# A change to a kernel

A Trainium2 kernel in raw Bass. Each change is traced through the code before it is run; then its result is given, and at the end why.

## The inputs

From the reference program:

~~~python
kernel_name = 'mk_adaln_d1_jaxref_r4_9f3fa3'
~~~

The reference program's inputs, by name, type and shape:

~~~text
L0_attn_x: float32 [1, 4096, 256]
L0_attn_mem: float32 [64, 256]
L0_attn_wq: float32 [256, 256]
L0_attn_wk: float32 [256, 256]
L0_attn_wv: float32 [256, 256]
L0_attn_wo: float32 [256, 256]
L0_attn_w1: float32 [1024, 256]
L0_attn_b1: float32 [1024]
L0_attn_w2: float32 [256, 1024]
L0_attn_b2: float32 [256]
L0_attn_lin1: float32 [256, 256]
L0_attn_lin2: float32 [256, 256]
L0_attn_alpha: float32 []
L0_attn_theta: float32 []
L0_ffn_wg: float32 [64, 256]
L0_ffn_shared_w1: float32 [1536, 256]
L0_ffn_shared_w2: float32 [256, 768]
L0_ffn_expert_w1: float32 [64, 1536, 256]
L0_ffn_expert_w2: float32 [64, 256, 768]
L0_c: float32 [1, 256]
L0_wmod: float32 [256, 1536]
~~~

## The kernel

This version passes the check below. Parts that the changes do not touch are left out, as marked.

~~~python
from contextlib import ExitStack
import concourse.bass as bass
from concourse import mybir
F32 = mybir.dt.float32
F32R = mybir.dt.float32r
BF16 = mybir.dt.bfloat16
I32 = mybir.dt.int32
U32 = mybir.dt.uint32
ALU = mybir.AluOpType
ACT = mybir.ActivationFunctionType
AX = mybir.AxisListType.X
P = 128
# ... lines 13 to 19 left out
TOKENS = 4096
TILES = TOKENS // P
CH = 512
TPC = CH // P
CHUNKS = TOKENS // CH
E = 64
TOPK = 8
FFN = 768
FC = FFN // P
CAP = 160
# ... lines 30 to 46 left out
def mm_split(nc, out, w, x, first, last):
    pairs = ((w[0], x[0]), (w[0], x[1]), (w[1], x[0]))
    for i, (a, b) in enumerate(pairs):
        ins = nc.tensor.matmul(out, a, b, start=first and i == 0, stop=last and i == 2, skip_group_check=True)
# ... lines 51 to 90 left out
def memory_stage(nc, T, buf, psum, S):
    with ExitStack() as ctx:
# ... lines 93 to 162 left out
        def bank(b, n=CH):
            return psum[b][:, 0:n]
        def mm(out, lhsT, rhs, first, last):
            return nc.tensor.matmul(out, lhsT, rhs, start=first, stop=last, skip_group_check=True)
# ... lines 167 to 176 left out
        def _(sp):
# ... lines 178 to 196 left out
            load_chunks(range(3, CHUNKS))
            sp.wait_ge(S("stats"), CHUNKS)
# ... lines 199 to 243 left out
        def _(pool):
# ... lines 245 to 292 left out
            def body(n, p, more):
# ... lines 294 to 304 left out
                if more:
# ... lines 306 to 333 left out
        def _(act):
# ... lines 335 to 360 left out
            def body(n, p, more):
# ... lines 362 to 399 left out
                if more:
# ... lines 401 to 432 left out
        def _(dve):
# ... lines 434 to 471 left out
            def deviations():
                dve.wait_ge(S("stats"), CHUNKS)
# ... lines 474 to 521 left out
            def body(n, p, mask, loads):
# ... lines 523 to 550 left out
                if not known(n, 1):
                    statistics(range(6, CHUNKS))
                    deviations()
                if loads is not None:
# ... lines 555 to 577 left out
                if loads is not None:
# ... lines 579 to 638 left out
        def _(pe):
# ... lines 640 to 674 left out
            def gradient(m, p, tail=False):
# ... lines 676 to 678 left out
                for j in range(4):
                    if j == 0:
                        pe.wait_ge(S("probT_lo" if tail else "v"), m + 1 if tail else n + 1)
                    elif j > 1 and not tail:
# ... lines 683 to 687 left out
                for j in range(4, 8):
                    if j < 6 and not tail:
# ... lines 690 to 703 left out
            def body(n, p, more):
# ... lines 705 to 752 left out
                if more:
# ... lines 754 to 790 left out
            gradient(LAST, 0, tail=True)
# ... lines 792 to 805 left out
def token_stage(nc, T, buf, psum, S):
    with ExitStack() as ctx:
# ... lines 808 to 815 left out
        s2T = split("s2T", [P, FC, D])
        before = sb("before", [P, P], BF16)
# ... lines 818 to 835 left out
        hm = sb("hm", [P, TPC, D])
# ... lines 837 to 858 left out
        def bank(b, n=CH):
            return psum[b][:, 0:n]
        def mm(out, lhsT, rhs, first, last):
            return nc.tensor.matmul(out, lhsT, rhs, start=first, stop=last, skip_group_check=True)
# ... lines 863 to 870 left out
        gT, sil, gTs = hidden, [hidden[:, FC + p, :] for p in range(2)], h2
        x2_last, hm_last = xT, swaT
        s2_raw = hidden[:, 0:FC // 2, :].rearrange("p j n -> p (j n)")
# ... lines 874 to 883 left out
        def _(sp):
# ... lines 885 to 889 left out
            def load_swaT(c):
                wait_past(sp, S("parts"), c)
                sp.dma_start(swaT[:], swaT_tiles[:, tiles(c), :]).then_inc(S("swaT_in"), 16)
            def load(c):
                wait_past(sp, S("x2"), c)
                sp.dma_start(x[:], x_rows[:, tiles(c), :]).then_inc(S("x_in"), 16)
            def store(c):
                sp.wait_ge(S("base"), 2 * c)
                sp.dma_start(out_rows[:, tiles(c - 1), :], base[:]).then_inc(S("base_out"), 16)
            load_xT(0)
            sp.dma_start(s1_raw, T["s1T"].rearrange("p k n -> p (k n)")).then_inc(S("s1_in"), 16)
            load_swaT(0)
            sp.dma_start(linT[:], T["linT"]).then_inc(S("lin_in"), 16)
            sp.dma_start(wgT[:], T["wgT"]).then_inc(S("wg_in"), 16)
            load(0)
            load_xT(1)
            sp.wait_ge(S("h2_low"), 4)
            sp.dma_start(s2_raw, T["s2T"].rearrange("p k n -> p (k n)")).then_inc(S("s2_in"), 16)
            load_xT(2)
            load_swaT(1)
            load(1)
            with sp.Fori(1, CHUNKS - 2) as c:
                load_xT(c + 2)
                load_swaT(c + 1)
                store(c)
                load(c + 1)
            load_swaT(CHUNKS - 1)
            store(CHUNKS - 2)
            load(CHUNKS - 1)
            store(CHUNKS - 1)
            sp.wait_ge(S("gT_low"), CHUNKS * FC)
            sp.dma_start(buf["early"][:, 0:DC * 2 * FFN], T["e1T"][0].rearrange("p k f -> p (k f)"))\
              .then_inc(S("w1_first"), 16)
            store(CHUNKS)
            sp.wait_ge(S("base_out"), 16 * CHUNKS)
            sp.wait_ge(S("w1_first"), 16)
        @block.gpsimd
        def _(pool):
            pool.memset(before[:], 1.0)
            pool.memset(every[:], 1.0)
            pool.memset(carry[:], 0.0).then_inc(S("set"), 1)
            pool.wait_ge(S("set"), 1)
            pool.affine_select(out=before[:], in_=before[:], compare_op=ALU.is_gt, fill=0.0, base=0,
                               pattern=[[1, P]], channel_multiplier=-1)
            pool.iota(slot_base[:], pattern=[[CAP, E]], base=1, channel_multiplier=0,
                      allow_small_or_imprecise_dtypes=True)
            pool.iota(token[:], pattern=[[P, TPC]], base=0, channel_multiplier=1).then_inc(S("route_const"), 1)
            def scatter(c):
                pool.wait_ge(S("index"), c)
                for t in range(TPC):
                    wait_apart(pool, S("row_part"), (c - 1) * TPC + t + 1, S("passed_pool"))
                    pool.tensor_copy(row[:, t % 2, :, D + 1:D + 2].bitcast(I32),
                                     token[:, t:t + 1].unsqueeze(1).to_broadcast([P, TOPK, 1])).then_inc(S("row"), 1)
                    wait_apart(pool, S("row"), (c - 1) * TPC + t + 1, S("passed_pool"))
                    for k in range(TOPK):
                        pool.indirect_dma_start(
                            out=T["slots"], out_offset=bass.IndirectOffsetOnAxis(ap=index[:, t, k:k + 1], axis=0),
                            in_=row[:, t % 2, k, :], in_offset=None,
                            bounds_check=last_slot, oob_is_err=False).then_inc(S(f"row_out{t % 2}"), 16)
                pool.tensor_scalar(token[:], token[:], float(CH), None, ALU.add).then_inc(S("token"), 1)
                pool.wait_ge(S("token"), c)
            last_slot = pool.to_reg(E * CAP - 1)
            scatter(1)
            with pool.Fori(2, CHUNKS + 1) as c:
                scatter(c)
            pool.wait_ge(S("row_out0"), CHUNKS * TPC // 2 * TOPK * 16)
            pool.wait_ge(S("row_out1"), CHUNKS * TPC // 2 * TOPK * 16)
        @block.scalar
        def _(act):
            def late(c):
                for g in range(2):
                    act.wait_ge(S("hT_mm"), 2 * c - 1 + g)
                    act.copy(hT[:, :, g * D:(g + 1) * D],
                             bank(g).rearrange("p (k t) -> p k t", k=DC)).then_inc(S("hT"), 1)
                act.wait_ge(S("hT"), 2 * c)
                act.copy(flat(hTs[0][:]), flat(hT[:])).then_inc(S("hT_high"), 1)
                act.wait_ge(S("lg"), c)
                act.activation(gate[:], lg[:], ACT.Exp).then_inc(S("gate_exp"), 1)
            def late_row(c, t, hm):
                act.wait_ge(S("w8"), (c - 1) * TPC + t + 1)
# ... lines 970 to 976 stand in the diff
                for j in range(FC):
                    act.wait_ge(S("sh_mm"), (c - 1) * 2 * FC + 2 * j + 1)
                    wait_past(act, S("gT"), (c - 1) * FC + max(j - 1, 0))
                    act.activation(sil[j % 2], bank(BANK_SH[2 * j]), ACT.Silu).then_inc(S("sil"), 1)
                    if j > 0:
                        high(j - 1)
# ... lines 983 to 988 stand in the diff
                act.wait_ge(S("xT_in"), 16 * (c + 1))
                wait_past(act, S("z_mm"), c * HC)
                act.copy(xTs[0][:], xT[:]).then_inc(S("xT_high"), 1)
            def body(c, after, more):
                for j in range(HC + 1):
                    if j < HC:
                        act.wait_ge(S("z_mm"), c * HC + j + 1)
                        wait_past(act, S("so_mm"), 2 * (c - 1))
                        act.activation(hidden[:, j, :], bank(BANK_Z[j]), ACT.Silu, bias=b1c[:, j:j + 1])\
                           .then_inc(S("h2"), 1)
                    if j > 0:
                        act.wait_ge(S("h2"), c * HC + j)
                        wait_past(act, S("om_mm"), 2 * c)
                        act.copy(h2[0][:, j - 1, :], hidden[:, j - 1, :]).then_inc(S("h2_high"), 1)
                if after:
                    late(c)
                if not after:
                    act.wait_ge(S("s1_in"), 16)
                    act.copy(flat(s1T[0][:]), s1_raw).then_inc(S("s1_high"), 1)
                if more:
                    x_high(c + 1)
                for g, (dst, banks) in enumerate(((g1, (5, 6)), (g2, (7, 0)))):
                    for m in range(DC):
                        act.wait_ge(S("lin_mm"), c * 4 + 2 * g + m + 1)
                        wait_past(act, S("mT_mm"), 2 * c)
                        if g == 1:
                            wait_past(act, S("base_out"), (c - 1) * 16)
# ... lines 1016 to 1022 stand in the diff
            act.copy(flat(s2T[0][:]), s2_raw).then_inc(S("s2_high"), 1)
            act.wait_ge(S("s2_low"), 1)
            body(1, True, True)
# ... lines 1026 to 1032 stand in the diff
            dve.wait_ge(S("route_const"), 1)
            def low(out, raw, high):
                return dve.tensor_tensor(out, raw, high.bitcast(F32), ALU.subtract)
            def x_low(c):
                dve.wait_ge(S("xT_high"), c + 1)
                low(xTs[1][:], xT[:], xTs[0][:]).then_inc(S("xT_low"), 1)
            def h2_low(c):
                for g in range(4):
                    dve.wait_ge(S("h2_high"), c * HC + 2 * g + 2)
                    part = slice(2 * g, 2 * g + 2)
                    low(flat(h2[1][:, part, :]), flat(hidden[:, part, :]), flat(h2[0][:, part, :]))\
                        .then_inc(S("h2_low"), 1)
            def route(c):
                lp = bank(2, TPC * E).rearrange("p (t e) -> p t e", t=TPC)
                dve.wait_ge(S("gate_mm"), c)
                dve.tensor_reduce(lmax[:], lp, AX, ALU.max).then_inc(S("lmax"), 1)
                dve.wait_ge(S("lmax"), c)
                dve.tensor_tensor(lg[:], lp, wide(lmax[:], E), ALU.subtract).then_inc(S("lg"), 1)
                dve.wait_ge(S("hT_high"), c)
                low(flat(hTs[1][:]), flat(hT[:]), flat(hTs[0][:])).then_inc(S("hT_low"), 1)
                dve.wait_ge(S("gate_exp"), c)
                dve.tensor_reduce(gsum[:], gate[:], AX, ALU.add).then_inc(S("gsum"), 1)
                dve.wait_ge(S("gsum"), c)
                dve.reciprocal(grec[:], gsum[:]).then_inc(S("grec"), 1)
                dve.wait_ge(S("grec"), c)
                dve.tensor_tensor(gate[:], gate[:], wide(grec[:], E), ALU.mult).then_inc(S("gate"), 1)
                wait_apart(dve, S("gate"), c, S("passed_dve"))
                for t in range(TPC):
                    ins = dve.max(top[:, t, :], gate[:, t, :])
                ins.then_inc(S("top"), 1)
                wait_apart(dve, S("top"), c, S("passed_dve"))
                for t in range(TPC):
                    dve.match_replace(out=rest[:, t, :], in_to_replace=top[:, t, :], in_values=gate[:, t, :],
                                      imm_value=-1.0)
                dve.tensor_reduce(wsum[:], top[:], AX, ALU.add).then_inc(S("rest"), 1)
                dve.wait_ge(S("rest"), c)
                dve.tensor_scalar(wsum[:], wsum[:], F32_EPS, None, ALU.max)
                dve.tensor_scalar(chosen_b[:], rest[:], 0.0, None, ALU.is_lt)
                dve.tensor_scalar(chosen[:], rest[:], 0.0, None, ALU.is_lt).then_inc(S("chosen"), 1)
                dve.wait_ge(S("chosen"), c)
                dve.reciprocal(wrec[:], wsum[:]).then_inc(S("wrec"), 1)
                dve.wait_ge(S("wrec"), c)
                dve.tensor_tensor(gate[:], gate[:], wide(wrec[:], E), ALU.mult).then_inc(S("weight"), 1)
            def slots_of(c):
                dve.wait_ge(S("rank_mm"), c)
                for t in range(TPC):
                    wait_past(dve, S("carry"), (c - 1) * TPC + t)
                    dve.tensor_tensor(rank[:, t, :], psum[1][:, D + t * E:D + (t + 1) * E], carry[:], ALU.add)\
                       .then_inc(S("rank"), 1)
                    dve.wait_ge(S("rank"), (c - 1) * TPC + t + 1)
                    dve.tensor_tensor(carry[:], carry[:], psum[1][:, t * E:(t + 1) * E], ALU.add)\
                       .then_inc(S("carry"), 1)
                dve.scalar_tensor_tensor(out=fits[:], in0=rank[:], scalar=float(CAP), in1=chosen[:],
                                         op0=ALU.is_lt, op1=ALU.mult)
                dve.tensor_tensor(slot[:], rank[:], slot_base[:].unsqueeze(1).to_broadcast([P, TPC, E]), ALU.add)\
                   .then_inc(S("fits"), 1)
                dve.wait_ge(S("fits"), c)
                dve.tensor_tensor(slot[:], slot[:], fits[:], ALU.mult).then_inc(S("slot"), 1)
                wait_apart(dve, S("slot"), c, S("passed_dve"))
                for t in range(TPC):
                    ins = dve.max(slot8[:, t, :], slot[:, t, :])
                ins.then_inc(S("slot8"), 1)
                dve.wait_ge(S("slot8"), c)
                dve.tensor_scalar(off[:], slot8[:], 1.0, float(OFF_LIST), ALU.is_lt, ALU.mult).then_inc(S("off"), 1)
                dve.wait_ge(S("off"), c)
                wait_past(dve, S("row_out0"), (c - 1) * 2 * TOPK * 16)
                wait_past(dve, S("row_out1"), (c - 1) * 2 * TOPK * 16)
                dve.scalar_tensor_tensor(out=index[:], in0=slot8[:], scalar=-1.0, in1=off[:], op0=ALU.add,
                                         op1=ALU.add).then_inc(S("index"), 1)
            def weights_of(c, t):
                if t == 0:
                    dve.wait_ge(S("weight"), c)
                    wait_past(dve, S("row_part"), (c - 1) * TPC)
                wait_past(dve, S("w8"), (c - 1) * TPC + t)
                for k in range(TOPK):
                    ins = dve.scalar_tensor_tensor(out=picked[:, k, :], in0=slot[:, t, :],
                                                   scalar=slot8[:, t, k:k + 1], in1=gate[:, t, :],
                                                   op0=ALU.is_equal, op1=ALU.mult, accum_out=w8[:, t, k:k + 1])
                ins.then_inc(S("w8"), 1)
            def merge(c):
# ... lines 1113 to 1118 left out
            def gT_low(c, j):
                dve.wait_ge(S("gT_high"), (c - 1) * FC + j + 1)
                low(gTs[1][:, j, :], gT[:, j, :], gTs[0][:, j, :]).then_inc(S("gT_low"), 1)
            def shared(c, weights):
                for j in range(FC):
                    if j in weights:
                        weights_of(c, j)
                    dve.wait_ge(S("sil"), (c - 1) * FC + j + 1)
                    dve.wait_ge(S("sh_mm"), (c - 1) * 2 * FC + 2 * j + 2)
                    wait_past(dve, S("so_mm"), (c - 1) * 2)
                    dve.tensor_tensor(gT[:, j, :], bank(BANK_SH[2 * j + 1]), sil[j % 2], ALU.mult)\
                       .then_inc(S("gT"), 1)
                    if j > 0:
                        gT_low(c, j - 1)
                gT_low(c, FC - 1)
            def base_rows(c, merges, x2):
                dve.wait_ge(S("merged"), merges)
                for g in range(2):
                    dve.wait_ge(S("so_mm"), 2 * c - 1 + g)
                    wait_past(dve, S("base_out"), (c - 1) * 16)
                    dve.tensor_tensor(base[:, 2 * g:2 * g + 2, :], bank(6 + g).rearrange("p (t d) -> p t d", t=2),
                                      mod[:, 5, :].unsqueeze(1).to_broadcast([P, 2, D]), ALU.mult)\
                       .then_inc(S("base_raw"), 1)
                    dve.wait_ge(S("base_raw"), 2 * c - 1 + g)
                    dve.tensor_tensor(base[:, 2 * g:2 * g + 2, :], base[:, 2 * g:2 * g + 2, :],
                                      x2[:, 2 * g:2 * g + 2, :], ALU.add).then_inc(S("base"), 1)
            def residual(c, x2, hm, last):
                dve.wait_ge(S("x_in"), 16 * (c + 1))
                for g in range(2):
                    dve.wait_ge(S("mT_mm"), 2 * c + g + 1)
                    if g == 0 and not last:
                        wait_past(dve, S("base"), 2 * c)
                    dve.tensor_tensor(x2[:, 2 * g:2 * g + 2, :], bank(2 + g).rearrange("p (t d) -> p t d", t=2),
                                      mod[:, 2, :].unsqueeze(1).to_broadcast([P, 2, D]), ALU.mult)\
                       .then_inc(S("x2_raw"), 1)
                dve.wait_ge(S("x2_raw"), 2 * c + 2)
                dve.tensor_tensor(x2[:], x2[:], x[:], ALU.add).then_inc(S("x2"), 1)
                dve.wait_ge(S("x2"), c + 1)
                for t in range(TPC):
                    ins = dve.bn_stats(stats[:, t, :], x2[:, t, :])
                ins.then_inc(S("stats"), 1)
                wait_apart(dve, S("stats"), c + 1, S("passed_dve"))
                for t in range(TPC):
                    ins = dve.bn_aggr(moments[:, t, :], stats[:, t, :])
                ins.then_inc(S("moments"), 1)
                dve.wait_ge(S("moments"), c + 1)
                inverse_sqrt(dve, S("rstd"), c, rstd[:], moments[:, :, 1], half[:])
                if not last:
                    wait_past(dve, S("hT_mm"), 2 * c)
                    wait_past(dve, S("row_part"), c * TPC)
                for t in range(TPC):
                    ins = dve.tensor_scalar(hm[:, t, :], x2[:, t, :], moments[:, t, 0:1], rstd[:, t:t + 1],
                                            ALU.subtract, ALU.mult)
                ins.then_inc(S("hn"), 1)
                dve.wait_ge(S("hn"), c + 1)
                dve.tensor_tensor(hm[:], hm[:], rows_of(mod[:, 4, :]), ALU.mult).then_inc(S("hscaled"), 1)
                dve.wait_ge(S("hscaled"), c + 1)
                dve.tensor_tensor(hm[:], hm[:], rows_of(mod[:, 3, :]), ALU.add).then_inc(S("hm"), 1)
            def body(c, after, more):
                h2_low(c)
                if after:
                    route(c)
                for m in range(DC):
                    dve.wait_ge(S("om_mm"), 2 * c + m + 1)
                    wait_past(dve, S("parts"), c)
                    dve.tensor_scalar(block_of(om, m), by_tile(bank(3 + m)), b2c[:, m:m + 1], None, ALU.add)\
                       .then_inc(S("om"), 1)
                if after:
                    slots_of(c)
                if after and more:
                    shared(c, range(TPC))
                elif after:
                    weights_of(c, 0)
                else:
                    dve.wait_ge(S("s1_high"), 1)
                    low(flat(s1T[1][:]), s1_raw, flat(s1T[0][:])).then_inc(S("s1_low"), 1)
                merge(c)
                if not after:
                    dve.wait_ge(S("s2_high"), 1)
                    low(flat(s2T[1][:]), s2_raw, flat(s2T[0][:])).then_inc(S("s2_low"), 1)
                if more:
                    x_low(c + 1)
                if more:
                    if after:
                        base_rows(c, c + 1, x2)
                    residual(c, x2, hm, False)
                else:
# ... lines 1206 to 1211 stand in the diff
            body(1, True, True)
# ... lines 1213 to 1219 stand in the diff
        @block.tensor
        def _(pe):
            def turn(out, src):
                return nc.tensor.transpose(out, src, ident[:])
            def turn_rows(c, hm):
                pe.wait_ge(S("hm"), c)
                for g in range(2):
                    for b in range(4):
                        k, t = b // 2, 2 * g + b % 2
                        ins = turn(psum[g][:, b * P:(b + 1) * P], hm[:, t, k * P:(k + 1) * P])
                    ins.then_inc(S("hT_mm"), 1)
            def gates(c):
                pe.wait_ge(S("hT"), 2 * c)
                for t in range(TPC):
                    for k in range(DC):
                        ins = mm(psum[2][:, t * E:(t + 1) * E], hT[:, k, t * P:(t + 1) * P], wgT[:, k, :],
                                 k == 0, k == DC - 1)
                ins.then_inc(S("gate_mm"), 1)
            def ranks(c):
                pe.wait_ge(S("chosen"), c)
# ... lines 1240 to 1246 stand in the diff
                        pe.wait_ge(S("x2_raw"), 2 * c + i + 1)
# ... lines 1248 to 1253 stand in the diff
                        if i in (3, 4, 5, 6):
                            pe.wait_ge(S("gated"), 4 * c + i - 2)
                    if i == 7:
                        pe.wait_ge(S("carry"), c * TPC)
                    if i >= 8:
                        pe.wait_ge(S("gT"), (c - 1) * FC + (i - 8) // 2 + 1)
                    col = (FC + j if part == 0 else j) * P
                    for k in range(DC):
# ... lines 1262 to 1267 stand in the diff
                            if g == 0 and t == 0:
                                pe.wait_ge(S("gT_low"), (c - 1) * FC + max(k, 2) + 1)
                            ins = mm_split(nc, psum[6 + g][:, t * D:(t + 1) * D],
                                           cut(gTs, slice(None), k, slice((2 * g + t) * P, (2 * g + t + 1) * P)),
                                           cut(s2T, slice(None), k, slice(None)), k == 0, k == FC - 1)
                    ins.then_inc(S("so_mm"), 1)
            def gate_of_attention(c, m):
                for k in range(DC):
                    ins = mm(bank(5 + m), linT[:, 0, k, m * P:(m + 1) * P], block_of(swaT, k), k == 0, k == DC - 1)
                ins.then_inc(S("lin_mm"), 1)
            def body(c, after, last=False):
                pe.wait_ge(S("xT_low"), c + 1)
                for j in range(HC):
                    if j in (2, 3):
                        wait_past(pe, S("x2_raw"), 2 * c - 3 + j)
                    if j == 6 and after:
                        wait_past(pe, S("base_raw"), 2 * c - 2)
                    for k in range(DC):
                        ins = mm_split(nc, bank(BANK_Z[j]), cut(w1T, slice(None), k, slice(j * P, (j + 1) * P)),
                                       [block_of(a, k) for a in xTs], k == 0, k == DC - 1)
                    ins.then_inc(S("z_mm"), 1)
                if not after:
                    pe.wait_ge(S("lin_in"), 16)
                pe.wait_ge(S("swaT_in"), 16 * (c + 1))
                pe.wait_ge(S("h2"), c * HC + 6)
                gate_of_attention(c, 0)
                if after:
                    turn_rows(c, hm)
                pe.wait_ge(S("h2"), c * HC + 7)
                gate_of_attention(c, 1)
                if after:
                    gates(c)
                pe.wait_ge(S("h2"), c * HC + 5)
                for m in range(DC):
                    for k in range(HC):
                        if m == 0 and k % 2 == 0:
                            pe.wait_ge(S("h2_low"), c * 4 + k // 2 + 1)
                        ins = mm_split(nc, bank(3 + m), cut(w2T, slice(None), k, slice(m * P, (m + 1) * P)),
                                       cut(h2, slice(None), k, slice(None)), k == 0, k == HC - 1)
                    ins.then_inc(S("om_mm"), 1)
                if after:
                    ranks(c)
                for k in range(DC):
                    pe.wait_ge(S("om"), 2 * c + k + 1)
                    for m in range(DC):
                        ins = mm(bank((7, 0)[m]), linT[:, 1, k, m * P:(m + 1) * P], block_of(om, k), k == 0, k == DC - 1)
# ... lines 1314 to 1320 stand in the diff
                for g in range(2):
                    for b in range(4):
                        t, k = 2 * g + b // 2, b % 2
# ... lines 1324 to 1330 stand in the diff
            pe.wait_ge(S("s2_low"), 1)
            body(1, True)
# ... lines 1333 to 1342 stand in the diff
            return ctx.enter_context(nc.sbuf_tensor("c_" + name, shape, dt))
        mod, ident = buf["mod"], buf["ident"]
        w1 = [buf["early"][:, 0:DC * 2 * FFN].rearrange("p (k f) -> p k f", k=DC), sb("w1_1", [P, DC, 2 * FFN])]
        w2 = [sb(f"w2_{p}", [P, FC, D]) for p in range(2)]
        xa = [sb(f"xa{q}", [P, ROW]) for q in range(4)]
        xb = [sb(f"xb{q}", [CAP_B, ROW]) for q in range(4)]
        xT = [sb(f"xT{p}", [P, DC, CAP]) for p in range(2)]
        sil = sb("sil", [P, FC, CAP])
        gT = [sb(f"gT{p}", [P, FC, CAP]) for p in range(2)]
        yT = sb("yT", [P, DC, CAP])
        ya = sb("ya", [P, D])
        yb = sb("yb", [CAP_B, D])
        H = FC // 2
        Y_BANK = (5, 7)
        def mm(out, lhsT, rhs, first, last):
            return nc.tensor.matmul(out, lhsT, rhs, start=first, stop=last, skip_group_check=True)
        def experts(eng, step):
            for n in range(4):
                step(n, n, 1, n // 2 + 1)
            with eng.Fori(1, E // 4) as i:
                for q in range(4):
                    step(i * 4 + q, q, i + 1, i * 2 + q // 2 + 1)
        block = ctx.enter_context(nc.Block())
        @block.sync
        def _(sp):
            def load_w2(n, p):
                wait_past(sp, S("y_mm"), n - 1)
                sp.dma_start(w2[p][:], T["e2T"][bass.ds(n, 1)].rearrange("a p k f -> p (a k) f"))\
                  .then_inc(S(f"w2_in{p}"), 16)
            def step(n, q, rows_in, weights_in):
                p = q % 2
                wait_past(sp, S("added"), (n - 3) * 32)
                sp.dma_start(xa[q][:], T["slots"][bass.ds(n * CAP, P), :]).then_inc(S(f"x_in{q}"), 16)
                sp.dma_start(xb[q][:], T["slots"][bass.ds(n * CAP + P, CAP_B), :]).then_inc(S(f"x_in{q}"), 16)
                if not isinstance(n, int) or n >= 1:
                    wait_past(sp, S("h_mm"), (n - 1) * 4)
                    sp.dma_start(w1[p][:], T["e1T"][bass.ds(n, 1)].rearrange("a p k f -> p (a k) f"))\
                      .then_inc(S(f"w1_in{p}"), 16)
                if not isinstance(n, int) or n >= 1:
                    load_w2(n - 1, 1 - p)
            experts(sp, step)
            load_w2(E - 1, 1)
        @block.scalar
        def _(act):
            def y_cols(n):
                for m in range(DC):
                    act.wait_ge(S("y_mm"), n + 1)
                    wait_past(act, S("yR_mm"), n)
                    ins = act.copy(yT[:, m, :], psum[Y_BANK[m]][:, 0:CAP])
                ins.then_inc(S("yT"), 1)
            def step(n, q, rows_in, weights_in):
                p = q % 2
                act.wait_ge(S("xT_mm"), n + 1)
                wait_past(act, S("h_mm"), (n - 1) * 4)
                act.copy(flat(xT[p][:]), psum[0][:, 0:DC * CAP]).then_inc(S("xT"), 1)
                if not isinstance(n, int) or n >= 1:
                    y_cols(n - 1)
                for g in range(2):
                    act.wait_ge(S("h_mm"), 4 * n + 2 * g + 1)
                    wait_past(act, S("gT"), 2 * n - 1 + g)
                    act.activation(flat(sil[:, g * H:(g + 1) * H, :]), psum[1 + 2 * g][:, 0:H * CAP], ACT.Silu)\
                       .then_inc(S("sil"), 1)
            experts(act, step)
            y_cols(E - 1)
        @block.vector
        def _(dve):
            def y_rows(n, q):
                dve.wait_ge(S("yR_mm"), n + 1)
                wait_past(dve, S("added"), n * 32)
                dve.scalar_tensor_tensor(out=ya[:], in0=psum[6][:, 0:D], scalar=xa[q][:, D:D + 1], in1=mod[:, 5, :],
                                         op0=ALU.mult, op1=ALU.mult)
                dve.scalar_tensor_tensor(out=yb[:], in0=psum[6][0:CAP_B, D:2 * D], scalar=xb[q][:, D:D + 1],
                                         in1=mod[0:CAP_B, 5, :], op0=ALU.mult, op1=ALU.mult).then_inc(S("y"), 1)
            def step(n, q, rows_in, weights_in):
                p = q % 2
                for g in range(2):
                    dve.wait_ge(S("sil"), 2 * n + g + 1)
                    dve.wait_ge(S("h_mm"), 4 * n + 2 * g + 2)
                    wait_past(dve, S("y_mm"), n - 1)
                    dve.tensor_tensor(flat(gT[p][:, g * H:(g + 1) * H, :]), psum[2 + 2 * g][:, 0:H * CAP],
                                      flat(sil[:, g * H:(g + 1) * H, :]), ALU.mult).then_inc(S("gT"), 1)
# ... lines 1424 to 1441 left out
        def _(pe):
# ... lines 1443 to 1450 left out
            def up(n, p, weights_in):
                wait_past(pe, S(f"w1_in{p}"), (weights_in - (1 - p)) * 16)
                pe.wait_ge(S("xT"), n + 1)
                for g in range(2):
                    for part in range(2):
                        wait_past(pe, S("sil" if part == 0 else "gT"), 2 * n - 1 + g)
                        for j in range(H):
                            col = ((FC if part == 0 else 0) + g * H + j) * P
# ... lines 1459 to 1462 left out
            def down(n, p, weights_in):
                pe.wait_ge(S(f"w2_in{p}"), weights_in * 16)
                wait_past(pe, S("yT"), n)
                for g in range(2):
                    pe.wait_ge(S("gT"), 2 * n + g + 1)
                    for m in range(DC):
                        for k in range(g * H, (g + 1) * H):
                            ins = mm(psum[Y_BANK[m]][:, 0:CAP], w2[p][:, k, m * P:(m + 1) * P], gT[p][:, k, :],
                                     k == 0, k == FC - 1)
# ... lines 1472 to 1479 left out
            def step(n, q, rows_in, weights_in):
                p = q % 2
                late = not isinstance(n, int) or n >= 1
                turn_x(n, q, rows_in)
                if late:
                    down(n - 1, 1 - p, weights_in - (1 - p))
                up(n, p, weights_in)
                if late:
# ... lines 1488 to 1503 left out
def kernel(**inputs):
# ... lines 1505 to 1513 left out
    arrays = {
# ... lines 1515 to 1533 left out
        "e2T": np.ascontiguousarray(e2.reshape(E, D, FC, P).transpose(0, 3, 2, 1)),
# ... lines 1535 to 1541 left out
    T["xT"] = nc.dram_tensor("xT_tiles", (TOKENS, D), F32, kind="Internal").ap()
    T["swaT"] = nc.dram_tensor("swaT_tiles", (TOKENS, D), F32, kind="Internal").ap()
# ... lines 1544 to 1547 left out
~~~

## The check

Each version is built for the chip and then run in the instruction-level simulator with its race detector on. The run must end, and the outputs must be finite and agree with the reference within bounds. A version can fail by a data race, a semaphore race, a deadlock, NaN or inf, wrong values, a read of memory that it has not written, or a refusal by the build. The simulator fills memory that was never written with NaN and refuses most reads of bytes that still belong to an earlier tile.

## Change 1, to the kernel above

~~~diff
--- before.py
+++ after.py
@@ -970,7 +970,7 @@
                 wait_past(act, S(f"row_out{t % 2}"), ((c - 1) * 2 + t // 2) * TOPK * 16)
                 act.copy(row[:, t % 2, :, 0:D], hm[:, t, :].unsqueeze(1).to_broadcast([P, TOPK, D]))
                 act.copy(row[:, t % 2, :, D:D + 1], w8[:, t, :].unsqueeze(2)).then_inc(S("row_part"), 1)
-            def late_shared(c, hm):
+            def late_shared(c, hm, before_rows=None):
                 def high(j):
                     act.wait_ge(S("gT"), (c - 1) * FC + j + 1)
                     act.copy(gTs[0][:, j, :], gT[:, j, :]).then_inc(S("gT_high"), 1)
@@ -983,6 +983,8 @@
                     if j in (0, 2):
                         late_row(c, j // 2, hm)
                 high(FC - 1)
+                if before_rows is not None:
+                    late(before_rows)
                 late_row(c, 2, hm)
                 late_row(c, 3, hm)
             def x_high(c):
@@ -1016,7 +1018,7 @@
                         act.activation(block_of(dst, m), by_tile(bank(banks[m])), ACT.Sigmoid)\
                            .then_inc(S("gated"), 1)
                 if after:
-                    late_shared(c, hm)
+                    late_shared(c, hm, None if more else CHUNKS)
             x_high(0)
             body(0, False, True)
             act.wait_ge(S("s2_in"), 16)
@@ -1026,7 +1028,6 @@
             with act.Fori(2, CHUNKS - 1) as c:
                 body(c, True, True)
             body(CHUNKS - 1, True, False)
-            late(CHUNKS)
             late_shared(CHUNKS, hm_last)
         @block.vector
         def _(dve):
@@ -1206,6 +1207,7 @@
                     weights_of(c, 1)
                     residual(c, x2_last, hm_last, True)
                     shared(c, (2, 3))
+                    route(CHUNKS)
                     base_rows(c, c + 1, x2)
             x_low(0)
             body(0, False, True)
@@ -1213,7 +1215,6 @@
             with dve.Fori(2, CHUNKS - 1) as c:
                 body(c, True, True)
             body(CHUNKS - 1, True, False)
-            route(CHUNKS)
             slots_of(CHUNKS)
             shared(CHUNKS, range(TPC))
             base_rows(CHUNKS, CHUNKS, x2_last)
@@ -1240,7 +1241,7 @@
                 flat = chosen_b[:].rearrange("p t e -> p (t e)")
                 mm(psum[1][:, 0:TPC * E], every[:], flat, True, True)
                 mm(psum[1][:, D:D + TPC * E], before[:], flat, True, True).then_inc(S("rank_mm"), 1)
-            def shared(c, tail, last=False):
+            def shared_up(c, tail, last=False):
                 for i in range(2 * FC):
                     j, part = i // 2, i % 2
                     if last and i < 2:
@@ -1248,6 +1249,8 @@
                     if i == 0:
                         pe.wait_ge(S("lg"), c)
                         pe.wait_ge(S("hT_low"), c)
+                    if tail and i == 4:
+                        pe.wait_ge(S("base_raw"), 2 * (c - 1))
                     if not tail:
                         if i == 1:
                             pe.wait_ge(S("om"), 2 * c + 2)
@@ -1262,6 +1265,7 @@
                         ins = mm_split(nc, bank(BANK_SH[i]), cut(s1T, slice(None), k, slice(col, col + P)),
                                        cut(hTs, slice(None), k, slice(None)), k == 0, k == DC - 1)
                     ins.then_inc(S("sh_mm"), 1)
+            def shared_down(c):
                 for g in range(2):
                     for t in range(2):
                         for k in range(FC):
@@ -1314,7 +1318,8 @@
                         if k == DC - 1:
                             ins.then_inc(S("lin_mm"), 1)
                 if after and not last:
-                    shared(c, False)
+                    shared_up(c, False)
+                    shared_down(c)
                 if last:
                     pe.wait_ge(S("lg"), c)
                 pe.wait_ge(S("merged"), c + 1)
@@ -1324,7 +1329,11 @@
                         ins = turn(psum[2 + g][:, b * P:(b + 1) * P], g1[:, t, k * P:(k + 1) * P])
                     ins.then_inc(S("mT_mm"), 1)
                 if last:
-                    shared(c, False, last=True)
+                    shared_up(c, False, last=True)
+                    pe.wait_ge(S("gT"), (c - 1) * FC + 5)
+                    turn_rows(c + 1, hm_last)
+                    gates(c + 1)
+                    shared_down(c)
             body(0, False)
             pe.wait_ge(S("wg_in"), 16)
             pe.wait_ge(S("s1_low"), 1)
@@ -1333,10 +1342,9 @@
             with pe.Fori(2, CHUNKS - 1) as c:
                 body(c, True)
             body(CHUNKS - 1, True, last=True)
-            turn_rows(CHUNKS, hm_last)
-            gates(CHUNKS)
             ranks(CHUNKS)
-            shared(CHUNKS, True)
+            shared_up(CHUNKS, True)
+            shared_down(CHUNKS)
 def expert_stage(nc, T, buf, psum, S):
     with ExitStack() as ctx:
         def sb(name, shape, dt=F32):
~~~

### Trace

1. The diff, in its order.
 - ACT `late_shared` gains `before_rows`. `late(before_rows)` runs after `high(FC - 1)` and before `late_row(c, 2/3)`. It touches hT, hTs[0], gate, lg, banks 0 and 1.
 - ACT body passes `CHUNKS` when `more` is false, and the trailing `late(CHUNKS)` goes.
 - DVE: `route(CHUNKS)` moves from after body(7) to between `shared(c, (2, 3))` and `base_rows(c, ...)` inside it. It touches bank 2, gate, hTs[1], top, rest, chosen.
 - PE: `shared` splits into `shared_up` and `shared_down`. A tail wait `base_raw >= 2*(c-1)` is added at i == 4.
 - PE last body: shared_up(7), wait gT, `turn_rows(8, hm_last)`, `gates(8)`, shared_down(7). The tail is ranks(8), shared_up(8), shared_down(8).

2. Bank map. `BANK_SH` is left out, but its waits describe it. With `last`, i = 0 and 1 wait on x2_raw 2c+1 and 2c+2, the reads of `bank(2 + g)`. i = 3..6 wait on gated, banks 5, 6, 7, 0. i = 7 waits on carry, bank 1. i >= 8 waits on gT of j = 0 and 1, so banks 2, 3, 4, 5 are reused. Pairs are j0: 2,3; j1: 4,5; j2: 6,7; j3: 0,1; j4: 2,3; j5: 4,5. This is inferred from waits rather than seen.

3. Does `turn_rows(8)` overwrite banks 0 and 1 while they are read? For c = 7 the new wait is gT >= 36+5 = 41. gT 40 is j3, whose DVE multiply reads bank 1 and waits on the `sil` that read bank 0. Bank 1's older rank data was covered at i = 7 by carry >= 28, and bank 0's sigmoid read at i = 6 by gated 32. Both banks are free.

4. Does `gates(8)` overwrite bank 2 too early? Bank 2 last held i = 8 (j4), read by ACT Silu and followed by gT 41. That is exactly the count waited for. The input hT needs `hT >= 16`, which late(8) supplies. Each t group starts and ends before the next in the bank, so the bit clearing described in the Trainium skill's PSUM page cuts no open sum.

5. hT and hTs being replaced while chunk 7 uses them. ACT reaches late(8) after `high(5)`, which waits gT >= 42. DVE issues that gT after sh_mm reaches 7's last count, so every shared_up(7) matmul has finished reading hTs. gates(7) read hT earlier on PE, and DVE's low part of 7 read hT before `hT_low >= 7`, which shared_up(7) waited for. hTs[1] is written by DVE in route(8) after shared(7), where sh_mm was complete. No old reader remains.

6. gate being overwritten. Formerly late(8) followed all four late_row(7) calls and their w8 waits. Now Exp writes gate before ACT waits for w8 27 and 28. Are weights_of(7,2) and (7,3) still reading gate? Exp waits `lg >= 8`, from route(8), which DVE issues after shared(7,(2,3)). The Trainium skill's PSUM page calls VectorE's queue strict FIFO, and its VectorE page says the next op does not start until the pipe is empty. ACT also passed gT 42, itself later in DVE order than weights_of(7,3). The write comes after those reads.

7. Other data route(8) replaces. lg and lmax: DVE waited gate_exp 7 in route(7). chosen_b: PE's ranks(7) ended before rank_mm 7, which slots_of(7) waited for. w8, slot, slot8 and index are not written by route, so late_row(7,2/3) still finds w8 of chunk 7 and reads `hm`, not `hm_last`. weights_of(8,0) overwrites w8 only after row_part >= 28. Row data keeps its values.

8. Deadlock walk for c = 7. DVE: weights_of 0 and 1, residual (hm 8), shared(7), route(8). PE: mT_mm, shared_up(7), gT 41, hm 8 (already issued ahead of shared), turn, wait hT 16. ACT: late_row 0 and 1 need w8 25 and 26, both ahead of residual; Silu and high up to j5; then late(8) needs hT_mm 15 and 16. PE gives these without needing gT_low, as shared_down comes later. hT 16 gives gates, gate_mm 8, lg 8. DVE arrives at route after gT_low(5), which needs gT_high 42, issued by ACT before late. DVE needs hT_high 8 (ACT, before its lg wait) and gate_exp 8. The chain closes without a cycle.

9. After route: base_rows(7) needs so_mm 13 and 14. PE shared_down(7) follows gates(8) and waits only for gT_low up to 42. Its banks 6 and 7 held j2, read by gT 39. Merged is 8 already, and base_out >= 96 comes from store(6). DVE then reaches slots_of(8), waiting rank_mm 8 and row_out of chunk 7. Pool's scatter(7) needs row_part 28, given by late_row(7,3), which ACT runs after Exp(8). Exp(8) does not wait on Pool. There is no ring here either.

10. Tail ranks(8) writes bank 1, last read by late(8). `chosen >= 8` follows gate_exp 8, which follows ACT's hT copies. That read is ordered.

11. Tail shared_up(8). i = 0 bank 2: lg 8. i = 1 bank 3: j4 of chunk 7, gT 41 passed. i = 2 and 3, banks 4 and 5: j5, gT 42; PE's shared_down(7) waited gT_low 42 at k = 5, which follows gT_high 42 and gT 42. i = 4 and 5, banks 6 and 7: base_rows(7) reads them. Previously lg 8 implied those reads; now lg 8 precedes them. The added wait is 2*(8-1) = 14, and base_raw reaches 14 exactly at the g = 1 read of bank 7. i = 6 bank 0: `hT_low >= 8` implies the ACT copy. i = 7: carry 32.

12. Does that new wait hang? base_raw 14 needs so_mm 14, issued earlier on PE, and DVE reaches base_rows(7) after route(8), which needs nothing from shared_up(8). Met.

13. gTs and gT reuse in chunk 8. DVE's gT write waits so_mm 14, so shared_down(7) has finished with gTs; ACT's high waits on that gT, and gT_low on gT_high. hm_last (swaT) is filled by residual before hm 8 and read by turn_rows(8) and late_row(8). Its readers in gate_of_attention(7) precede, and that relation is unchanged. The tail's `late_shared(CHUNKS, hm_last)` has the default None, so late(8) runs once; hT, hT_mm, gate_exp and gate_mm totals are unchanged.

14. `wait_apart` and the SBUF layout lines are left out. route's buffers already live beside x2, base and h2 in middle trips, and beside gT during shared, so nothing printed makes the new overlap alias.

15. Weighing: the riskiest access is the tail write of banks 6 and 7 against base_rows(7), closed by `pe.wait_ge(S("base_raw"), 2 * (c - 1))`. Next is turn and gates against banks 0 to 2, closed by the gT 41 wait. No fault found; the forecast is that the version passes.

Verdict before the run: it passes the check (chance of passing: 88 in 100).

### Result

The version passed the check.

## Why change 1 passed

A near version failed with a data race:

~~~text
PsumBankConflict: PSUM bank conflict (core 0): PE WRITE(bank6) and the earlier DVE READ(bank6) both use PSUM bank 6, partitions 0-31, and nothing orders them: the earlier instruction is DVE instruction #2256 and engine PE is only synchronized with DVE instructions through #2253.
Prior Instruction I-4818 : DVE TensorTensor wait:S[b_base_out]>=96 out=[dt.float32@b_g2_set:[[1024, 128], [1, 512]]] in=[dt.float32@bank6_set:[[512, 128], [1, 512]], dt.float32@mod_set+1280:[[1536, 128], [0, 2], [1, 256]]] op=AluOpType.mult  update:S[b_base_raw]++1
[cut]
~~~

From that version to this one:

~~~diff
--- before.py
+++ after.py
@@ -1250,4 +1250,6 @@
                         pe.wait_ge(S("lg"), c)
                         pe.wait_ge(S("hT_low"), c)
+                    if tail and i == 4:
+                        pe.wait_ge(S("base_raw"), 2 * (c - 1))
                     if not tail:
                         if i == 1:
~~~

The version passes because the route of chunk 8 was moved ahead of the base rows of chunk 7 and the tie this broke was replaced. Formerly `route(CHUNKS)` ran on DVE after `base_rows(c, c + 1, x2)` with c = 7, so PE's waits on `lg` and `hT_low` at 8, at i = 0 of the tail `shared`, also covered the reads of banks 6 and 7 in `base_rows(7)`. After the move those two counts come before these reads, and the tail `shared_up(CHUNKS, True)` could write bank 6 too soon.

The line that keeps it right is `pe.wait_ge(S("base_raw"), 2 * (c - 1))` at i == 4. For c = 8 it waits for 14, the increment made by the g = 1 read of bank 7; the g = 0 read of bank 6 makes 13.

The near version differs only by lacking that line. Its message names the DVE multiply that reads bank 6, waits on `base_out` at 96 (c = 7) and increments `base_raw`, against a PE write; PE is synchronized only through #2253, and the read is #2256. The rule is the message's: two engines on one PSUM bank and quadrant need an order. The PSUM page of the Trainium skill states the same hazard for the chip, as a collision error.

The trace in hindsight. The forecast was right, and step 11 decided it: it saw that "now lg 8 precedes them" and recounted the wait as 14. Step 12 showed that the wait can be met.

Step 6 leans on "the next op does not start until the pipe is empty". The VectorE page adds that an op which is not held starts earlier. What remains is strict FIFO and `lg` at 8, issued after the last chunk 7 reads of `gate`.

Step 2 inferred the bank map, since `BANK_SH` is left out; the message's bank 6 fits i == 4. Step 14 rested on left-out allocations and `wait_apart`; the pass settles that doubt for the simulator, while a chip run is not run. The other counts recheck: gT 41, hT_mm 15 and 16, so_mm 13 and 14.

To carry over. When a block moves earlier on one engine, list the reads it used to follow, find each wait elsewhere that covered them only through that block's increments, and check that a wait which proves the last of those reads, directly or through what it implies, now covers every PSUM bank involved.
